# A change to a kernel

A Trainium2 kernel in raw Bass. Each change is traced through the code before it is run; then its result is given, and at the end why.

## The inputs

From the reference program:

~~~python
kernel_name = 'mk_xattn_ffn_d1_seqx_r4_475a6a'
~~~

The reference program's inputs, by name, type and shape:

~~~text
x: float32 [2, 512, 512]
ctx_2048: float32 [2, 1024, 512]
L0_xattn_q_w: float32 [512, 512]
L0_xattn_q_b: float32 [512]
L0_xattn_k_w: float32 [512, 512]
L0_xattn_k_b: float32 [512]
L0_xattn_v_w: float32 [512, 512]
L0_xattn_v_b: float32 [512]
L0_xattn_k_img_w: float32 [512, 512]
L0_xattn_k_img_b: float32 [512]
L0_xattn_v_img_w: float32 [512, 512]
L0_xattn_v_img_b: float32 [512]
L0_xattn_o_w: float32 [512, 512]
L0_xattn_o_b: float32 [512]
L0_xattn_norm_q_w: float32 [512]
L0_xattn_norm_k_w: float32 [512]
L0_xattn_norm_k_img_w: float32 [512]
L0_ffn_in_gamma: float32 [512]
L0_ffn_in_beta: float32 [512]
L0_ffn_agg_w: float32 [512, 512]
L0_ffn_agg_b: float32 [512]
L0_ffn_pn_gamma: float32 [512]
L0_ffn_pn_beta: float32 [512]
L0_ffn_d1_w: float32 [512, 2048]
L0_ffn_d1_b: float32 [2048]
L0_ffn_d2_w: float32 [2048, 512]
L0_ffn_d2_b: float32 [512]
L0_ffn_bc_w: float32 [512, 512]
L0_ffn_bc_b: float32 [512]
L0_ffn_gate_w: float32 [512, 512]
L0_ffn_gate_b: float32 [512]
L0_ffn_out_gamma: float32 [512]
L0_ffn_out_beta: float32 [512]
~~~

## The kernel

This version passes the check below. Parts that the changes do not touch are left out, as marked.

~~~python
from contextlib import ExitStack
import numpy as np
import concourse.bass as bass
from concourse import mybir
F32 = mybir.dt.float32
F32R = mybir.dt.float32r
ALU = mybir.AluOpType
ACT = mybir.ActivationFunctionType
AX = mybir.AxisListType
P = 128
D = 512
KC = D // P
NB = 2
TOK = 512
KEYS = 1024
IMG = 257
IMG_CHUNK = IMG // P
NH = 16
HD = D // NH
HPG = P // HD
NG = NH // HPG
QH = TOK // 2
# ... lines 23 to 29 stand in the diff
F_TAIL = 3
LEAD = 4
HID = 2048
K_STEPS = 4
CHUNKS = 2
EPS_LN = 1e-5
# ... lines 36 to 43 left out
def make_plan():
    plan = []
    add = lambda *e: plan.append(e)
    def proj(tile):
        kind = TILES[tile]
        for oc in range(KC):
            for piece in range(2 if kind[0] == 'k' and kind[2] == 0 else 1):
                add('proj', tile, oc, piece)
    def v(b, chunks):
        for c in chunks:
            if c == IMG_CHUNK:
# ... lines 55 to 57 left out
            add('vstore', b, c if c < IMG_CHUNK else c + 1)
    add('split', 0)
    add('xstat', 1)
    add('xnorm', 1)
    for n in range(4):
        add('xT', 1, n)
    add('split', 1)
    add('xstat', 0)
    add('xnorm', 0)
    proj(0)
    for n in range(4):
        add('xT', 0, n)
    add('split', 2)
    add('sumsq', 0)
    add('split', 3)
    proj(1)
    add('norm', 0)
    add('split', 4)
    proj(2)
    add('sumsq', 1)
    add('norm', 1)
    add('split', 5)
    add('split', 6)
    proj(3)
    add('sumsq', 2)
    add('norm', 2)
    v(0, range(0, 1))
    add('sumsq', 3)
    v(0, range(1, 4))
    add('norm', 3)
    add('split', 7)
    v(0, range(4, 8))
    add('split', 8)
# ... lines 91 to 93 left out
    add('sumsq', 4)
    add('norm', 4)
    v(1, range(0, 1))
    add('sumsq', 5)
    v(1, range(1, 4))
    add('norm', 5)
    v(1, range(4, 8))
    add('phase2')
# ... lines 102 to 106 left out
    extra, post = {}, {}
    def at(step, *e):
        extra.setdefault(step, []).append(e)
# ... lines 110 to 118 left out
    at(s + 3, 'ch_ln', 0)
    at(s + 3, 'ch_stat', 1)
    at(s + 4, 'ch_ln', 1)
    at(s + 5, 'ch_turn', 0)
    at(s + 6, 'ch_agg')
    at(s + 6, 'ch_stat', 2)
    s += 7
    for k in range(K_STEPS):
        at(s, 'ch_ln', 2 + k)
        at(s + 1, 'ch_turn', 1 + k)
        s = closed(s + 2)
        for kc in range(KC):
            at(s + kc // CHUNKS, 'ch_d1', k, kc)
# ... lines 132 to 135 left out
        for m in range(KC):
            at(s + m // CHUNKS, 'ch_d2', k, m)
# ... lines 138 to 141 left out
        s += 1
    at(s, 'ch_turn', 1 + K_STEPS)
    at(s + 1, 'ch_bc')
    at(s + 2, 'ch_spread', 0)
    at(s + 2, 'ch_spread', 1)
    s += 3
# ... lines 148 to 154 stand in the diff
                     (4, ('f_gate', f, 1)),
                     (5, ('f_exp', f)), (6, ('f_sig', f)), (8, ('f_stat2', f)), (9, ('f_out', f))):
            older = extra.setdefault(s + n, [])
            older.insert(1 if e == ('f_gate', f, 1) and older[:1] == [('f_gate', f, 0)] else 0, e)
        s += F_EVERY if s < 8 * NU else F_TAIL
# ... lines 160 to 166 stand in the diff
            extra.setdefault(s, []).insert(n if k == 3 else 0, ('o', k, n))
# ... lines 168 to 174 stand in the diff
            if r % 8 == 0 and r > 0 and r // 8 + 2 < NU:
                add('load', r // 8 + 2)
            if r % 8 == 1 and r // 8 + 1 < NU and r > 8:
                add('load_v', r // 8 + 1)
        if 1 <= r <= 8 * NU:
# ... lines 180 to 185 stand in the diff
        if r < 12:
            add('late', r)
        for e in extra.get(r, []):
            plan.append(e)
        if t < 8 * NU:
            add('S1', t)
        if t % 8 == 0 and t <= 8 * NU:
            add('shift', t // 8 - 1)
        plan += post.get(r, [])
    plan.insert(plan.index(('S1', 8)), ('maxes', 0))
    plan.insert(plan.index(('S1', 9)) + 1, ('shift', 0))
    return plan
TILES = [('q', 1), ('q', 0), ('k', 0, 0), ('k', 0, 1), ('k', 1, 0), ('k', 1, 1)]
SPLITS = ['wq', 'wki', 'wk', 'c00', 'c01', 'wvi', 'wv', 'c10', 'c11']
JOBS = {'xT': 'dve', 'proj': 'act', 'sumsq': 'act', 'v': 'act', 'vimg': 'act', 'shift': 'dve', 'o': 'dve',
        'ch_turn': 'dve', 'ch_agg': 'dve', 'ch_d1': 'dve', 'ch_hT': 'dve', 'ch_d2': 'dve', 'ch_sum': 'dve',
        'ch_bc': 'dve', 'ch_spread': 'dve', 'f_turn': 'act', 'f_gate': 'dve'}
PV_BANK = 3
SUM_BANK = 6
SHARED_BANK = 7
def build(nc, T, out):
    plan = make_plan()
    jobs = [e for e in plan if e[0] in JOBS and not (e[0] in ('ch_d1', 'ch_d2') and e[2] < KC - 1)
            and not (e[0] == 'f_gate' and e[2] == 0)]
    for n, e in enumerate(plan):
        if e[0] in ('ch_d1', 'ch_d2', 'f_gate') and e[2] == 0:
# ... lines 212 to 214 left out
    job_at = {e: n for n, e in enumerate(jobs)}
# ... lines 216 to 218 left out
    n_late = next(n for n, e in enumerate(jobs) if in_plan[e] > in_plan[('S1', 8 * NU - 1)] and e[0].startswith('f_'))
# ... lines 220 to 224 left out
    def before_in_bank(bank, n):
        return max((m for m in range(n) if bank_of[m] == bank), default=None)
    def pieces(tile):
        kind = TILES[tile]
        if kind[0] == 'q':
            return [('wq', 0, 512, 0, 512, QB, None)]
        if kind[2] == 1:
            return [('wk', 0, 512, 0, 512, KB, NK)]
        return [('wki', 0, IMG + 1, 0, IMG, KIB, NKI), ('wk', IMG - 1, 512, IMG, 512, KB, NK)]
    def unit(u):
        k = u // NG
        return 1 - k // NB, k % NB, u % NG
# ... lines 237 to 240 left out
    with ctx:
        base = (nc.sbuf_base + 63) // 64 * 64
        KB_ = 1024
        def sb(name, shape, dt, off):
            return nc.alloc_sbuf_tensor_at(name, shape, dt, offset=base + int(off))
        kst = sb("kst", [P, PAIRS, 2, KEYS], F32R, 0)
        qst = sb("qst", [P, PAIRS, 2, QH], F32R, 48 * KB_)
        o = 60 * KB_
        colp = sb("colp", [P, len(COLS), KC], F32, o); o += 256
        rows = sb("rows", [P, 4, D], F32, o); o += 8 * KB_
        chrow = sb("chrow", [P, D], F32, o); o += 2 * KB_
        d1b = sb("d1b", [P, D], F32, o)
        bcb0 = sb("bcb0", [P, D], F32, o); o += 2 * KB_
# ... lines 254 to 261 left out
        negt = sb("negt", [P, 2, 2, 2, HPG], F32, o); o += 128
        ones = sb("ones", [P, 3, HD], F32, o); o += 384
# ... lines 264 to 273 left out
        crow = sb("crow", [8, 2, QH], F32R, o); o += 2 * KB_
        assert o % 32 == 0
        arena = o
        o += 96 * KB_
        rest = o
        xin = sb("xin", [P, 8, D], F32, 0)
        raw = sb("raw", [P, 2, KC, D], F32, 16 * KB_)
        token_parts = [sb(f"tok{i}", [P, 2, KC, 512], F32R, arena + 16 * KB_ * i) for i in range(2)]
        w_at = {'wki': 2, 'wk': 3, 'wvi': 4, 'wv': 5, 'wq': 4}
        w_parts = {n: sb("p_" + n, [P, 2, KC, D], F32R, arena + 16 * KB_ * i) for n, i in w_at.items()}
        raw4 = sb("raw4", [P, 2, KC, 512], F32, 32 * KB_)
        sq4 = sb("sq4", [P, KC, 512], F32, rest)
        ind_in = sb("ind_in", [4, KEYS], F32, rest)
        ssum = sb("ssum", [P, 512], F32, rest + 8 * KB_)
        rt = sb("rt", [P, 2, 512], F32, rest + 10 * KB_)
        hl = sb("hl", [P, 2, 2, 512], F32R, rest + 14 * KB_)
        vbuf = sb("vbuf", [P, 2, D], F32, rest + 22 * KB_)
        ind = sb("ind", [4, KEYS], F32R, rest + 26 * KB_)
        d1 = sb("d1", [P, KC, HID], F32, arena)
# ... lines 293 to 302 stand in the diff
        hb = sb("hb", [P, D], F32, o + 4 * KB_)
        hT = sb("hT", [P, KC, P], F32, o + 6 * KB_)
        tT = sb("tT", [P, KC, 32], F32, o + 8 * KB_)
        x2e = sb("x2e", [P, 8 - XS, D], F32, arena)
        x2n = sb("x2n", [P, NX, D], F32, arena + 4 * KB_)
        wg = sb("wg", [P, KC, D], F32, arena + 64 * KB_)
        xTt = sb("xTt", [P, 2, KC, P], F32, arena + 12 * KB_)
        zt = sb("zt", [P, NX, D], F32, arena + 16 * KB_)
        attT = sb("attT", [P, NG, QH], F32, rest + 17 * KB_)
        bcb1 = sb("bcb1", [P, D], F32, rest + 21 * KB_)
        x2s = sb("x2s", [P, XS, D], F32, rest + 23 * KB_)
        def residual(f):
            return x2s[:, f, :] if f < XS else x2e[:, f - XS, :]
        psum = ctx.enter_context(nc.psum_tensor("psum", [P, 8, 512], F32))
        score2 = psum[:, 4:6, :].rearrange("p b n -> p (b n)")
        kscr = nc.dram_tensor("kscr", (2, NB, D, KEYS), F32).ap()
        qscr = nc.dram_tensor("qscr", (2, 2, D, NB * QH), F32).ap()
        vscr = nc.dram_tensor("vscr", (NB, CH + 1, P, D), F32).ap()
        def sem(name):
            return ctx.enter_context(nc.semaphore(name))
# ... lines 323 to 332 left out
        job_done = sem("job_done")
# ... lines 334 to 342 left out
        max_done = sem("max_done")
        negm_done = sem("negm_done")
        shift_loaded = [sem(f"shift_loaded{i}") for i in range(2)]
        s2_done = sem("s2_done")
        exp2_done = sem("exp2_done")
# ... lines 348 to 353 stand in the diff
        dve_order = sem("dve_order")
        pool_order = sem("pool_order")
        qw_ready = sem("qw_ready")
# ... lines 357 to 363 stand in the diff
        ch_rstd = sem("ch_rstd")
        ch_norm = sem("ch_norm")
        gelu_in = sem("gelu_in")
        gelu_done = sem("gelu_done")
        tb_ready = sem("tb_ready")
# ... lines 369 to 398 left out
        def _(sp):
            x_t = T['x'].rearrange("b (q p) d -> p b q d", p=P)
            def load_raw(i):
                name = SPLITS[i]
                if name[0] == 'w':
                    src = T[name].rearrange("(k p) n -> p k n", p=P)
                else:
                    c0 = int(name[1]) * KEYS + int(name[2]) * 512
                    src = T['ctxT'].rearrange("(k p) n -> p k n", p=P)[:, :, c0:c0 + 512]
# ... lines 408 to 415 left out
            def split(i):
# ... lines 417 to 419 left out
            def norm(tile):
                kind = TILES[tile]
                for oc in range(KC):
                    n = KC * tile + oc
                    if kind[0] == 'q':
                        dst = qscr[:, kind[1], oc * P:(oc + 1) * P, :]
                    else:
                        dst = kscr[:, kind[1], oc * P:(oc + 1) * P, 512 * kind[2]:512 * kind[2] + 512]
                    sp.wait_ge(norm_done, n + 1)
                    sp.dma_start(dst.rearrange("s p n -> p s n"), hl[:, n % 2].bitcast(F32)).then_inc(hl_stored[n % 2], 16)
            def vstore(b, c):
                i = (CH + 1) * b + c
                n = job_at[('vimg', b)] if c == IMG_CHUNK else job_at[('v', b, c - (c > IMG_CHUNK))]
                sp.wait_ge(emptied_by['act'], emptied(n)[1])
                sp.dma_start(vscr[b, c], vbuf[:, i % 2, :]).then_inc(v_stored[i % 2], 16)
            def load(u):
                h, b, g = unit(u)
                if u == 0:
# ... lines 438 to 441 left out
                    sp.wait_ge(job_done, job_at[('xT', 0, 3)] + 1)
# ... lines 443 to 446 left out
                for pp in range(2):
                    n = 2 * u + pp
                    slot = n % PAIRS
                    if n >= PAIRS:
                        sp.wait_ge(s2_done, 8 * ((n - PAIRS) // 2 + 1))
                    else:
                        for jj in range(2):
                            sp.dma_start(kst[96:100, slot, jj, :].bitcast(F32), ind[:, :].bitcast(F32)).then_inc(ind_placed, 16)
                    r0 = P * g + 64 * pp
                    for part, row in ((0, 0), (0, 32), (1, 64)):
                        src = kscr[part, b, r0:r0 + 64, :].rearrange("(j d) n -> d j n", d=HD)
                        sp.dma_start(kst[row:row + 32, slot].bitcast(F32), src).then_inc(pair_loaded[slot], 16)
                    for part, row in ((0, 0), (1, 32), (0, 64)):
                        src = qscr[part, h, r0:r0 + 64, b * QH:(b + 1) * QH].rearrange("(j d) n -> d j n", d=HD)
                        sp.dma_start(qst[row:row + 32, slot].bitcast(F32), src).then_inc(pair_loaded[slot], 16)
            def load_v(u):
                h, b, g = unit(u)
                if u == 0:
                    for s in range(2):
                        sp.wait_ge(v_stored[s], 16 * (CH + 1))
                    sp.wait_ge(job_done, last_k + 1)
                if u >= 2:
                    sp.wait_ge(pv_done, 8 * (u - 1))
                sp.dma_start(vring[:, u % 2], vscr[b, :, :, P * g:P * (g + 1)].rearrange("c p n -> p c n")).then_inc(v_loaded[u % 2], 16)
            def shift(u):
                sp.wait_ge(emptied_by['dve'], emptied(job_at[('shift', u)])[1])
                slot = pair_slot(u, 0)[0]
                for part in range(2):
                    row = 96 + 2 * part
                    sp.dma_start(qst[row:row + 2, slot:slot + 2].rearrange("s a b n -> s (a b) n").bitcast(F32),
# ... lines 477 to 482 left out
            def f_out(f):
                h, b, _ = unit(NG * (f // 2))
# ... lines 485 to 487 left out
            steps = {'split': split, 'norm': norm, 'vstore': vstore, 'load': load, 'load_v': load_v, 'shift': shift,
                     'ch_row': ch_row, 'f_out': f_out}
            for e in plan:
                if e[0] in steps:
                    steps[e[0]](*e[1:])
            sp.wait_ge(out_stored, 16 * 8)
        @block.tensor
        def _(pe):
            def open_bank(n):
                m = before_in_bank(bank_of[n], n)
                if n >= n_late and bank_of[n] != SHARED_BANK and m < n_first:
                    pe.wait_ge(max_done, 16 * NU)
                elif m is not None:
                    eng, count = emptied(m)
                    pe.wait_ge(emptied_by[eng], count)
                return psum[:, bank_of[n], :]
            def xT(h, n):
                job = job_at[('xT', h, n)]
                ps = open_bank(job)
# ... lines 507 to 509 left out
                for kc in range(KC):
                    mm = pe.transpose(ps[:, kc * P:(kc + 1) * P], xin[:, 4 * h + n, kc * P:(kc + 1) * P], ident[:, :])
                mm.then_inc(job_done, 1)
            def three_passes(ps, left, right):
                for kc in range(KC):
                    for a, b in ((0, 0), (0, 1), (1, 0)):
                        mm = pe.matmul(ps, left(a, kc), right(b, kc), start=(kc == 0 and a + b == 0), stop=(kc == KC - 1 and a == 1))
                return mm
            def proj(tile, oc, piece):
                kind = TILES[tile]
                w, c0, c1 = pieces(tile)[piece][:3]
                job = job_at[('proj', tile, oc, piece)]
                ps = open_bank(job)
                if oc == 0 and piece == 0:
                    if kind[0] == 'q':
                        pe.wait_ge(emptied_by['dve'], emptied(job_at[('xT', kind[1], 3)])[1])
                        pe.wait_ge(lo_done, i_split['wq'] + 1)
                    else:
                        pe.wait_ge(lo_done, max(i_split[tok_of[kind]], i_split['wk']) + 1)
                x = token_parts[1 - kind[1] if kind[0] == 'q' else kind[2]]
                wt = w_parts[w]
                three_passes(ps[:, 0:c1 - c0], lambda a, kc: wt[:, a, kc, oc * P:(oc + 1) * P],
                             lambda a, kc: x[:, a, kc, c0:c1]).then_inc(job_done, 1)
            def sumsq(tile):
                ps = open_bank(job_at[('sumsq', tile)])
# ... lines 535 to 537 left out
                pe.matmul(ps, inv_d[:, :].to_broadcast([P, P]), ssum[:, :], start=True, stop=True).then_inc(job_done, 1)
            def v_job(job, b, c, w):
                ps = open_bank(job)
# ... lines 541 to 545 left out
                three_passes(ps, lambda a, kc: x[:, a, kc, t0:t0 + P], lambda a, kc: wt[:, a, kc, :]).then_inc(job_done, 1)
            def v(b, c):
                v_job(job_at[('v', b, c)], b, c, 'wvi' if c < IMG_CHUNK else 'wv')
            def vimg(b):
                v_job(job_at[('vimg', b)], b, IMG_CHUNK, 'wvi')
            def bank_before_attention(bank):
                eng, count = emptied(before_in_bank(bank, n_first))
                pe.wait_ge(emptied_by[eng], count)
            def S1(t):
                u, s = t // 8, t % 8
                j, qt = s // 2, s % 2
                slot, jj, rnd = pair_slot(u, j)
                if s % 4 == 0:
                    pe.wait_ge(pair_loaded[slot], 96 * (rnd + 1))
                for half in range(2):
# ... lines 561 to 565 left out
                    pe.matmul(psum[:, n % 3, :], qst[0:96, slot, jj, qt * P:(qt + 1) * P],
                              kst[0:96, slot, jj, half * 512:(half + 1) * 512], start=True, stop=True).then_inc(s1_done, 1)
            def S2(r):
                u, c = r // 8, r % 8
                if r == 0:
                    pe.wait_ge(ind_placed, 16 * 2 * PAIRS)
                    bank_before_attention(4)
                    bank_before_attention(5)
                else:
# ... lines 575 to 583 stand in the diff
                u, c = r // 8, r % 8
                if c == 0:
                    pe.wait_ge(v_loaded[u % 2], 16 * (u // 2 + 1))
                    if u == 0:
                        bank_before_attention(PV_BANK)
                        bank_before_attention(SUM_BANK)
# ... lines 590 to 603 stand in the diff
                pe.wait_ge(negm_done, u + 1)
                for qt in range(2):
                    mm = pe.transpose(ps[0:8, qt * P:(qt + 1) * P], negm[:, u % 2, qt * 8:qt * 8 + 8], ident[:, :])
                mm.then_inc(job_done, 1)
            def o(k, n):
# ... lines 609 to 617 stand in the diff
                src = chx
                if i == 1 + K_STEPS:
                    pe.wait_ge(emptied_by['dve'], emptied(job_at[('ch_sum', K_STEPS - 1)])[1])
                    src = th
                else:
                    pe.wait_ge(ch_norm, i + 2)
                for kc in range(KC):
                    mm = pe.transpose(ps[:, kc * 32:(kc + 1) * 32], src[:, kc * P:(kc + 1) * P], ident[0:32, 0:32])
                mm.then_inc(job_done, 1)
            def thin(ps, w):
                for kc in range(KC):
                    mm = pe.matmul(ps[0:32, :], tT[:, kc, :], w[:, kc, :], start=(kc == 0), stop=(kc == KC - 1))
# ... lines 630 to 637 stand in the diff
                    open_bank(job_at[('ch_d1', k, KC - 1)])
                    if k == 0:
                        pe.wait_ge(late_loaded['d1'], 64)
                for j in range(4):
                    mm = pe.matmul(ps[32 * j:32 * j + 32, :], tT[:, kc, :], d1[:, kc, 512 * j:512 * (j + 1)],
                                   start=(kc == 0), stop=(kc == KC - 1))
                if kc == KC - 1:
                    mm.then_inc(job_done, 1)
            def ch_hT(k):
                ps = open_bank(job_at[('ch_hT', k)])
                pe.wait_ge(gelu_done, k + 1)
                for m in range(4):
                    mm = pe.transpose(ps[:, m * P:(m + 1) * P], hb[:, m * P:(m + 1) * P], ident[:, :])
                mm.then_inc(job_done, 1)
            def ch_d2(k, j):
                ps = psum[:, SHARED_BANK, :]
                if j == 0:
                    open_bank(job_at[('ch_d2', k, KC - 1)])
                    if k == 0:
                        pe.wait_ge(late_loaded['d2'], 64)
                for m in range(4):
                    mm = pe.matmul(ps[32 * m:32 * m + 32, :], hT[:, m, 32 * j:32 * j + 32], d2[:, 4 * j + m, :],
                                   start=(j == 0), stop=(j == 3))
                if j == KC - 1:
                    mm.then_inc(job_done, 1)
            def ch_sum(k):
                ps = open_bank(job_at[('ch_sum', k)])
# ... lines 665 to 672 stand in the diff
                pe.matmul(ps, ident[0:32, b:b + 1].to_broadcast([32, P]), chx[:, :], start=True, stop=True).then_inc(job_done, 1)
            def f_turn(f):
                ps = open_bank(job_at[('f_turn', f)])
                pe.wait_ge(x2n_done, f + 1)
                for kc in range(KC):
                    mm = pe.transpose(ps[:, kc * P:(kc + 1) * P], x2n[:, f % NX, kc * P:(kc + 1) * P], ident[:, :])
                mm.then_inc(job_done, 1)
            def f_gate(f, half):
                ps = psum[:, bank_of[job_at[('f_gate', f, 1)]], :]
                if half == 0:
                    open_bank(job_at[('f_gate', f, 1)])
                    pe.wait_ge(emptied_by['act'], emptied(job_at[('f_turn', f)])[1])
                    if f == 0:
                        pe.wait_ge(late_loaded['wg'], 16)
                for kc in (2 * half, 2 * half + 1):
                    mm = pe.matmul(ps, xTt[:, f % 2, kc, :], wg[:, kc, :], start=(kc == 0), stop=(kc == KC - 1))
                if half == 1:
                    mm.then_inc(job_done, 1)
            steps = {'xT': xT, 'proj': proj, 'sumsq': sumsq, 'v': v, 'vimg': vimg, 'S1': S1, 'S2': S2, 'PV': PV,
                     'shift': shift, 'o': o, 'ch_turn': ch_turn, 'ch_agg': ch_agg, 'ch_d1': ch_d1, 'ch_hT': ch_hT,
                     'ch_d2': ch_d2, 'ch_sum': ch_sum, 'ch_bc': ch_bc, 'ch_spread': ch_spread, 'f_turn': f_turn,
                     'f_gate': f_gate}
            for e in plan:
                if e[0] in steps:
                    steps[e[0]](*e[1:])
        @block.scalar
        def _(act):
            for dst, src in ((colp[:], T['cols']), (ident[:, :], T['ident']), (sel[:, :], T['sel'])):
                act.dma_start(dst, src).then_inc(const_loaded, 16)
            act.dma_start(ind_in[:, :], T['ind']).then_inc(const_loaded, 16)
            for i, n in enumerate(('d2_b', 'agg_b', 'bc_b')):
                act.dma_start(chrow[32 * i:32 * i + 32, :], T[n].partition_broadcast(32)).then_inc(const_loaded, 16)
            for j in range(4):
                act.dma_start(d1b[32 * j:32 * j + 32, :], T['d1_b'][512 * j:512 * (j + 1)].partition_broadcast(32)).then_inc(const_loaded, 16)
            act.dma_start(rows[:, 0:2, :], T['rows'][0:2].partition_broadcast(P)).then_inc(const_loaded, 16)
            act.dma_start(rows[:, 2:4, :], T['rows'][2:4].partition_broadcast(P)).then_inc(const_loaded, 16)
# ... lines 709 to 716 left out
            def split(i):
                name = SPLITS[i]
                act.wait_ge(raw_loaded[i % 2], 16 * (i // 2 + 1))
                if name in split_after:
                    act.wait_ge(job_done, split_after[name] + 1)
                dst = w_parts[name] if name[0] == 'w' else token_parts[int(name[2])]
                act.activation(dst[:, 0], raw[:, i % 2], ACT.Copy).then_inc(hi_done, 1)
            def xstat(h):
                act.wait_ge(x_mean, 2 - h)
                rstd(rs[:, 4 * h:4 * h + 4], mv[:, 4 * h:4 * h + 4, 1], epsln[:, 0:1]).then_inc(x_rstd, 1)
            def proj(tile, oc, piece):
                _, c0, _, k0, k1, bias, _ = pieces(tile)[piece]
# ... lines 729 to 736 left out
                act.wait_ge(job_done, job + 1)
                src = psum[:, bank_of[job], k0 - c0:k1 - c0]
                b = colp[:, bias, oc:oc + 1]
                act.activation(raw4[:, tile % 2, oc, k0:k1], src, ACT.Identity, bias=b)
                act.activation(sq4[:, oc, k0:k1], src, ACT.Square, bias=b).then_inc(emptied_by['act'], 1)
            def sumsq(tile):
                job = job_at[('sumsq', tile)]
                if tile >= 2:
                    act.wait_ge(norm_done, KC * (tile - 1))
                act.wait_ge(job_done, job + 1)
                r = rt[:, tile % 2, :]
                n = emptied(job)[1]
                act.activation(r, psum[:, bank_of[job], :], ACT.Ln, bias=epsf[:, 0:1]).then_inc(emptied_by['act'], 1)
                act.wait_ge(emptied_by['act'], n)
                act.activation(r, r, ACT.Exp, scale=-0.5).then_inc(rms_done, 1)
            def fill_vbuf(i, job, scale):
                if i >= 2:
                    act.wait_ge(v_stored[i % 2], 16 * (i // 2))
                act.wait_ge(job_done, job + 1)
                act.activation(vbuf[:, i % 2, :], psum[:, bank_of[job], :], ACT.Copy, scale=scale).then_inc(emptied_by['act'], 1)
            def v(b, c):
                fill_vbuf((CH + 1) * b + c + (c >= IMG_CHUNK), job_at[('v', b, c)], mask[:, 1:2] if c == IMG_CHUNK else 1.0)
            def vimg(b):
                fill_vbuf((CH + 1) * b + IMG_CHUNK, job_at[('vimg', b)], mask[:, 0:1])
# ... lines 761 to 767 stand in the diff
                if u >= 1:
                    act.wait_ge(attn_done, u)
                act.copy(pvc[:].rearrange("p s n -> p (s n)"), psum[:, PV_BANK, :]).then_inc(pv_emptied, 1)
                r = rsum[:].rearrange("p s n -> p (s n)")
                act.activation(r, psum[:, SUM_BANK, :], ACT.Ln).then_inc(pv_emptied, 1)
                act.wait_ge(pv_emptied, 2 * (u + 1))
                act.activation(r, r, ACT.Exp, scale=-1.0).then_inc(rsum_done, 1)
# ... lines 775 to 784 left out
            def f_turn(f):
                job = job_at[('f_turn', f)]
                act.wait_ge(job_done, job + 1)
                act.copy(xTt[:, f % 2].rearrange("p k n -> p (k n)"), psum[:, bank_of[job], :]).then_inc(emptied_by['act'], 1)
# ... lines 789 to 803 left out
            steps = {'split': split, 'xstat': xstat, 'proj': proj, 'sumsq': sumsq, 'v': v, 'vimg': vimg, 'attn': attn,
                     'S2': S2, 'ch_rstd': ch_rstd_of, 'ch_gelu': ch_gelu, 'f_stat': f_stat, 'f_turn': f_turn,
                     'f_exp': f_exp, 'f_sig': f_sig, 'f_stat2': f_stat2}
            for e in plan:
                if e[0] in steps:
                    steps[e[0]](*e[1:])
        @block.vector
        def _(dve):
# ... lines 812 to 819 left out
            dve.memset(ones[:, 0, :], 1.0)
            dve.memset(ones[:, 1, :], 0.0)
            link(dve.memset(ones[:, 2, :], 1.0))
            dve.memset(mask[0:1, 0:1], 1.0)
            dve.memset(mask[0:1, 1:2], 0.0)
            dve.memset(ones[0:1, 1, :], 1.0)
            link(dve.memset(ones[0:1, 2, :], 0.0))
            dve.memset(epsf[:, :], EPS)
            dve.memset(inv_d[:, :], 1.0 / D).then_inc(ones_ready, 1)
# ... lines 829 to 832 left out
            def stats(src, st, mean_var):
                link(dve.bn_stats(st, src))
                return dve.bn_aggr(mean_var, st)
            def split(i):
# ... lines 837 to 840 left out
            def xstat(h):
# ... lines 842 to 849 left out
            def xnorm(h):
# ... lines 851 to 856 left out
            def xT(h, n):
                job = job_at[('xT', h, n)]
                dve.wait_ge(job_done, job + 1)
                src = psum[:, bank_of[job], :].rearrange("p (k n) -> p k n", k=KC)
# ... lines 861 to 864 left out
            def norm(tile):
                kind = TILES[tile]
                dve.wait_ge(rms_done, tile + 1)
                for oc in range(KC):
                    n = KC * tile + oc
                    x = raw4[:, tile % 2, oc, :]
                    for _, _, _, k0, k1, _, w in pieces(tile):
                        wcol = qw[:, oc:oc + 1] if w is None else colp[:, w, oc:oc + 1]
                        ins = dve.scalar_tensor_tensor(x[:, k0:k1], x[:, k0:k1], wcol, rt[:, tile % 2, k0:k1], ALU.mult, ALU.mult)
# ... lines 874 to 878 left out
            def S1(t):
# ... lines 880 to 882 left out
                for half in range(2):
                    n = 2 * t + half
                    dve.wait_ge(s1_done, n + 1)
                    if half == 0:
                        dve.tensor_reduce(neg, psum[:, n % 3, 0:IMG], AX.X, ALU.max, negate=True)
                    k0 = IMG if half == 0 else 0
                    dve.tensor_reduce(negt[:, u % 2, qt, half, j:j + 1], psum[:, n % 3, k0:512], AX.X, ALU.max, negate=True)\
                       .then_inc(max_done, 1)
            def maxes(u):
                dve.wait_ge(max_done, 16 * (u + 1))
# ... lines 893 to 899 stand in the diff
                    dve.wait_ge(job_done, job_at[('o', u // NG - 1, 1)] + 1)
                dve.tensor_tensor(pvc[:], pvc[:], rsum[:], ALU.mult).then_inc(attn_mult, 1)
                dve.wait_ge(attn_mult, u + 1)
                dve.scalar_tensor_tensor(attT[:, g, :], pvc[:, 0, :], vbias[:, g:g + 1], pvc[:, 1, :], ALU.add, ALU.add)\
                   .then_inc(attn_done, 1)
            def shift(u):
# ... lines 906 to 908 left out
                dve.wait_ge(job_done, job + 1)
                src = psum[0:8, bank_of[job], 0:QH]
                link(dve.tensor_copy(crow[:, 0, :], src))
                dve.tensor_tensor(crow[:, 1, :], src, crow[:, 0, :], ALU.subtract).then_inc(emptied_by['dve'], 1)
            def o(k, n):
                job = job_at[('o', k, n)]
                f = 2 * k + n
                dve.wait_ge(res_ready, f + 1)
                dve.wait_ge(job_done, job + 1)
                dve.tensor_tensor(residual(f), psum[:, bank_of[job], :], residual(f), ALU.add).then_inc(emptied_by['dve'], 1)
            def ch_stat(i):
# ... lines 920 to 922 left out
                elif i == 1:
                    dve.wait_ge(ch_norm, 1)
                else:
                    job = job_at[('ch_agg',)] if i == 2 else job_at[('ch_sum', i - 3)]
                    dve.wait_ge(emptied_by['dve'], emptied(job)[1])
                stats(src[:, :], cst[0:32, :], cmv[0:32, :]).then_inc(ch_stats, 1)
            def ch_ln(i):
                src = chx if i < 2 else th
                dve.wait_ge(ch_stats, i + 1)
                dve.wait_ge(ch_rstd, i + 1)
                dve.tensor_scalar(chx[:, :], src[:, :], cmv[0:32, 0:1], crs[0:32, 0:1], ALU.subtract, ALU.mult).then_inc(ch_norm, 1)
            def ch_turn(i):
                job = job_at[('ch_turn', i)]
                dve.wait_ge(job_done, job + 1)
                for kc in range(KC):
                    src = psum[:, bank_of[job], kc * 32:(kc + 1) * 32]
# ... lines 939 to 944 left out
            def ch_agg():
                job = job_at[('ch_agg',)]
                dve.wait_ge(job_done, job + 1)
                dve.tensor_tensor(th[:, :], psum[0:32, bank_of[job], :], chrow[32:64, :], ALU.add).then_inc(emptied_by['dve'], 1)
            def ch_d1(k, kc):
                if kc < KC - 1:
                    return
                job = job_at[('ch_d1', k, KC - 1)]
                dve.wait_ge(job_done, job + 1)
                dve.tensor_tensor(hb[:, :], psum[:, bank_of[job], :], d1b[:, :], ALU.add).then_inc(gelu_in, 1)
                dve.wait_ge(gelu_in, k + 1)
                dve.engine_nop().then_inc(emptied_by['dve'], 1)
            def ch_hT(k):
                job = job_at[('ch_hT', k)]
                dve.wait_ge(job_done, job + 1)
                dve.tensor_copy(hT[:].rearrange("p k n -> p (k n)"), psum[:, bank_of[job], :]).then_inc(emptied_by['dve'], 1)
            def ch_d2(k, j):
                if j < KC - 1:
                    return
                job = job_at[('ch_d2', k, KC - 1)]
                dve.wait_ge(job_done, job + 1)
                dve.tensor_copy(hb[:, :], psum[:, bank_of[job], :]).then_inc(emptied_by['dve'], 1)
            def ch_sum(k):
                job = job_at[('ch_sum', k)]
                dve.wait_ge(tb_ready, k + 1)
                dve.wait_ge(job_done, job + 1)
                dve.tensor_tensor(th[:, :], psum[0:32, bank_of[job], :], th[:, :], ALU.add).then_inc(emptied_by['dve'], 1)
            def ch_bc():
                job = job_at[('ch_bc',)]
                dve.wait_ge(job_done, job + 1)
                dve.tensor_tensor(chx[:, :], psum[0:32, bank_of[job], :], chrow[64:96, :], ALU.add).then_inc(emptied_by['dve'], 1)
            def ch_spread(b):
                job = job_at[('ch_spread', b)]
                dve.wait_ge(job_done, job + 1)
                dve.tensor_copy((bcb0, bcb1)[b][:, :], psum[:, bank_of[job], :]).then_inc(emptied_by['dve'], 1)
# ... lines 980 to 982 left out
            def f_norm(f):
# ... lines 984 to 989 left out
            def f_gate(f, half):
# ... lines 991 to 995 left out
                dve.wait_ge(job_done, job + 1)
                z = zt[:, f % NX, :]
                dve.tensor_tensor(z, psum[:, bank_of[job], :], rows[:, R_GATE, :], ALU.add).then_inc(emptied_by['dve'], 1)
# ... lines 999 to 1003 left out
            def f_out(f):
                z = zt[:, f % NX, :]
                dve.wait_ge(f_stats, f_stat_count[('f_stat2', f)])
                dve.wait_ge(f_rstd, f_stat_count[('f_stat2', f)])
                dve.wait_ge(x2b_ready, f + 1)
# ... lines 1009 to 1015 stand in the diff
                     'f_stat2': f_stat2, 'f_out': f_out}
            for e in plan:
                if e[0] in steps:
                    steps[e[0]](*e[1:])
        @block.gpsimd
        def _(pool):
# ... lines 1022 to 1026 left out
            def sumsq(tile):
                pool.wait_ge(emptied_by['act'], emptied(job_at[('proj', tile, KC - 1, len(pieces(tile)) - 1)])[1])
                if tile >= 1:
                    pool.wait_ge(job_done, job_at[('sumsq', tile - 1)] + 1)
                link(pool.tensor_tensor(ssum[:, :], sq4[:, 0, :], sq4[:, 1, :], ALU.add))
                link(pool.tensor_tensor(ssum[:, :], ssum[:, :], sq4[:, 2, :], ALU.add))
                pool.tensor_tensor(ssum[:, :], ssum[:, :], sq4[:, 3, :], ALU.add).then_inc(sumsq_added, 1)
            def load_res(f):
                h, b, _ = unit(NG * (f // 2))
                pool.dma_start(residual(f), T['x'][b, (2 * h + f % 2) * P:(2 * h + f % 2 + 1) * P, :]).then_inc(res_loaded, 16)
# ... lines 1037 to 1042 stand in the diff
                pool.wait_ge(job_done, job_at[('ch_d2', K_STEPS - 1, KC - 1)] + 1)
                pool.dma_start(wg[:], T['wg'].rearrange("(k p) n -> p k n", p=P)).then_inc(late_loaded['wg'], 16)
                pool.wait_ge(res_loaded, 16 * 8)
                for f in range(XS, 8):
                    add_o_bias(f)
            def phase2():
                pool.wait_ge(job_done, last_v + 1)
                for s in range(2):
                    pool.wait_ge(hl_stored[s], stores_of(6))
                    pool.wait_ge(v_stored[s], 16 * (CH + 1))
# ... lines 1053 to 1067 stand in the diff
                    pool.dma_start(d1[:, kc, :], T['d1'][kc * P:(kc + 1) * P, :]).then_inc(late_loaded['d1'], 16)
                elif i < 11:
                    c = 4 * (i - 7)
                    pool.dma_start(d2[:, c:c + 4, :], T['d2'][c * P:(c + 4) * P, :].rearrange("(k p) n -> p k n", p=P))\
                        .then_inc(late_loaded['d2'], 16)
                else:
                    pool.wait_ge(max_done, 48)
                    pool.memset(chx[:, :], 0.0).then_inc(chx_zero, 1)
            def ch_d1(k, kc):
                if kc > 0:
# ... lines 1078 to 1086 stand in the diff
            def f_sig(f):
                h, b, _ = unit(NG * (f // 2))
                z = zt[:, f % NX, :]
                pool.wait_ge(gate_done, f + 1)
                if f < 2:
# ... lines 1092 to 1098 stand in the diff
                    steps[e[0]](*e[1:])
def kernel(**inputs):
    import concourse.bacc as bacc
    from concourse.bass_utils import run_bass_kernel_spmd
    get = lambda n: np.asarray(inputs[n])
# ... lines 1104 to 1107 left out
    host = {
        'x': get('x'),
        'ctxT': get('ctx_2048').reshape(NB * KEYS, D).T,
        'wq': get('L0_xattn_q_w').T, 'wk': get('L0_xattn_k_w').T, 'wki': get('L0_xattn_k_img_w').T,
        'wv': get('L0_xattn_v_w').T, 'wvi': get('L0_xattn_v_img_w').T, 'wo': get('L0_xattn_o_w').T,
        'wg': get('L0_ffn_gate_w'), 'agg': get('L0_ffn_agg_w'), 'bc': get('L0_ffn_bc_w'),
        'd1': get('L0_ffn_d1_w'), 'd2': get('L0_ffn_d2_w'),
        'cols': np.stack([get(n).reshape(KC, P).T for n in COLS], axis=1),
# ... lines 1116 to 1122 left out
    T = {n: nc.dram_tensor(n, a.shape, F32, kind="ExternalInput").ap() for n, a in arrays.items()}
    out = nc.dram_tensor("out", (NB, TOK, D), F32, kind="ExternalOutput").ap()
    build(nc, T, out)
    r = run_bass_kernel_spmd(nc, [arrays], core_ids=[0])
    return r.results[0]["out"]
~~~

## The check

Each version is built for the chip and then run in the instruction-level simulator with its race detector on. The run must end, and the outputs must be finite and agree with the reference within bounds. A version can fail by a data race, a semaphore race, a deadlock, NaN or inf, wrong values, a read of memory that it has not written, or a refusal by the build. The simulator fills memory that was never written with NaN and refuses most reads of bytes that still belong to an earlier tile. The race detector takes semaphore waits and drains, with what follows from them, as order. Queue order serves between TensorE's matmuls and transposes, except in the row-tile case below; on another engine it does not order a compute instruction's write after an earlier compute instruction's read, whatever the distance. It also counts as data races, when nothing orders them, two engines on one PSUM bank and 32-partition quadrant, reads included; two matmuls from different row tiles of one tiling mode into one bank and quadrant; and two Pool instructions in which different Q7 cores both read or both write the same 16 partitions, the cores being counted from each operand's start partition. A wait on an engine's compute instruction covers its earlier compute instructions. Most reads of SBUF or PSUM bytes last written under another tensor's name are refused, padding included.

## Change 1, to the kernel above

~~~diff
--- before.py
+++ after.py
@@ -23,7 +23,9 @@
 NU = 2 * NB * NG
 CH = KEYS // P
 PAIRS = 6
-NP = 2
+NP = 3
+ORDER = (3, 4, 5, 6, 7, 2, 0, 1)
+N_ADDED = 5
 NX = 4
 XS = 6
 F_EVERY = 3
@@ -148,7 +150,7 @@
     at(s, 'res2')
     for f in range(8):
         if f >= 6:
-            s = max(s, 8 * NU)
+            s = max(s, 8 * NU + 1)
         while (s + 4 + ahead) % 8 == 1 and s + 4 < 8 * NU:
             s += 1
         for n, e in ((0, ('f_stat', f)), (1, ('f_norm', f)), (2, ('f_turn', f)), (3, ('f_gate', f, 0)),
@@ -160,7 +162,7 @@
     cut = {s for s, es in extra.items() for e in es if e[0] in ('ch_d1', 'ch_d2', 'f_gate') and e[2] > 0
            and not any(x[:2] == e[:2] and x[2] == 0 for x in es)}
     for k in range(4):
-        s = 8 * NG * (k + 1) + (1 if k < 3 else 0)
+        s = 8 * NG * (k + 1) + 1
         for n in range(2):
             while s in cut:
                 s += 1
@@ -168,7 +170,7 @@
             s += 1 if k < 3 else 0
     for t in range(ahead):
         add('S1', t)
-    last = max(max(extra), 8 * NU)
+    last = max(max(extra), 8 * NU + 1)
     for r in range(last + 1):
         if r < 8 * NU:
             add('S2', r)
@@ -180,6 +182,8 @@
             add('PV', r - 1)
             if r % 8 == 0:
                 add('attn', r // 8 - 1)
+        if r % 8 == 1 and r > 8:
+            add('weigh', r // 8 - 1)
         t = r + ahead
         if t % 8 == 0 and t // 8 <= NU:
             add('maxes', t // 8 - 1)
@@ -293,10 +297,10 @@
         vring = sb("vring", [P, 2, CH + 1, P], F32, arena + 32 * KB_)
         pvc = sb("pvc", [P, 2, QH], F32, arena + 41 * KB_)
         rsum = sb("rsum", [P, 2, QH], F32, arena + 43 * KB_)
-        wo = sb("wo", [P, KC, D], F32, arena + 48 * KB_)
-        aggbc = sb("aggbc", [P, KC, D], F32, arena + 56 * KB_)
+        prob = sb("prob", [P, NP, HPG * QH], F32, arena + 45 * KB_)
+        added = sb("added", [P, HPG * QH], F32, arena + 57 * KB_)
         d2 = sb("d2", [P, HID // P, D], F32, arena + 64 * KB_)
-        prob = sb("prob", [P, NP, HPG * QH], F32, rest)
+        wbuf = sb("wbuf", [P, KC, D], F32, rest)
         o = rest + 8 * KB_
         chx = sb("chx", [32, D], F32, o)
         th = sb("th", [32, D], F32, o + 2 * KB_)
@@ -348,6 +352,7 @@
         pv_done = sem("pv_done")
         pv_emptied = sem("pv_emptied")
         rsum_done = sem("rsum_done")
+        added_done = sem("added_done")
         attn_mult = sem("attn_mult")
         attn_done = sem("attn_done")
         act_order = sem("act_order")
@@ -357,7 +362,8 @@
         ones_ready = sem("ones_ready")
         res_loaded = sem("res_loaded")
         res_ready = sem("res_ready")
-        late_loaded = {n: sem("loaded_" + n) for n in ('wo', 'wg', 'agg', 'd1', 'd2', 'bc')}
+        late_loaded = {n: sem("loaded_" + n) for n in ('wg', 'd1', 'd2')}
+        w_loaded = sem("w_loaded")
         chx_zero = sem("chx_zero")
         row_loaded = sem("row_loaded")
         ch_stats = sem("ch_stats")
@@ -575,9 +581,10 @@
                     pe.wait_ge(exp2_done, r)
                 if c == 0:
                     pe.wait_ge(shift_loaded[u % 2], 16 * 2 * (u // 2 + 1))
+                k0 = ORDER[c] * P
                 for j in range(HPG):
                     slot, jj, _ = pair_slot(u, j)
-                    mm = pe.matmul(score2[:, j * QH:(j + 1) * QH], kst[0:100, slot, jj, c * P:(c + 1) * P],
+                    mm = pe.matmul(score2[:, j * QH:(j + 1) * QH], kst[0:100, slot, jj, k0:k0 + P],
                                    qst[0:100, slot, jj, :], start=True, stop=True)
                 mm.then_inc(s2_done, 1)
             def PV(r):
@@ -590,14 +597,25 @@
                     else:
                         pe.wait_ge(pv_emptied, 2 * u)
                 pe.wait_ge(exp2_done, r + 1)
-                parts = ((c, 0, 0),) if c < IMG_CHUNK else ((c, 1, 0), (c + 1, 2, 1)) if c == IMG_CHUNK else ((c + 1, 0, 1),)
-                for vc, kind, st in parts:
-                    first, last = vc in (0, IMG_CHUNK + 1), vc in (IMG_CHUNK, CH)
-                    for bank in (PV_BANK, SUM_BANK):
-                        for j in range(HPG):
-                            left = vring[:, u % 2, vc, 32 * j:32 * j + 32] if bank == PV_BANK else ones[:, kind, :]
-                            mm = pe.matmul(psum[32 * j:32 * j + 32, bank, st * QH:(st + 1) * QH], left,
-                                           prob[:, r % NP, j * QH:(j + 1) * QH], start=first, stop=last)
+                k = ORDER[c]
+                for vc, st in ((k + 1, 1),) if k > IMG_CHUNK else ((3, 1), (2, 0)) if k == IMG_CHUNK else ((k, 0),):
+                    for j in range(HPG):
+                        mm = pe.matmul(psum[32 * j:32 * j + 32, PV_BANK, st * QH:(st + 1) * QH], vring[:, u % 2, vc, 32 * j:32 * j + 32],
+                                       prob[:, r % NP, j * QH:(j + 1) * QH], start=(vc in (ORDER[0] + 1, 2)), stop=(vc in (3, ORDER[-1])))
+                def add_sum(kind, source, st, first, last):
+                    for j in range(HPG):
+                        mm = pe.matmul(psum[32 * j:32 * j + 32, SUM_BANK, st * QH:(st + 1) * QH], ones[:, kind, :],
+                                       source[:, j * QH:(j + 1) * QH], start=first, stop=last)
+                    return mm
+                if c == N_ADDED:
+                    mm = add_sum(2, prob[:, r % NP, :], 1, True, False)
+                elif c == N_ADDED + 1:
+                    pe.wait_ge(added_done, (N_ADDED - 1) * (u + 1))
+                    add_sum(0, added, 1, False, True)
+                    add_sum(1, prob[:, (r - 1) % NP, :], 0, True, False)
+                    mm = add_sum(0, prob[:, r % NP, :], 0, False, False)
+                elif c == N_ADDED + 2:
+                    mm = add_sum(0, prob[:, r % NP, :], 0, False, True)
                 mm.then_inc(pv_done, 1)
             def shift(u):
                 ps = open_bank(job_at[('shift', u)])
@@ -609,9 +627,11 @@
                 ps = open_bank(job_at[('o', k, n)])
                 pe.wait_ge(attn_done, NG * (k + 1))
                 if k == 0:
-                    pe.wait_ge(late_loaded['wo'], 16)
+                    pe.wait_ge(w_loaded, 16)
+                elif n == 0 and k >= 2:
+                    pe.wait_ge(w_loaded, 16 * (2 * k - 1))
                 for g in range(NG):
-                    mm = pe.matmul(ps, attT[:, g, n * P:(n + 1) * P], wo[:, g, :], start=(g == 0), stop=(g == NG - 1))
+                    mm = pe.matmul(ps, attT[:, g, n * P:(n + 1) * P], wbuf[:, g, :], start=(g == 0), stop=(g == NG - 1))
                 mm.then_inc(job_done, 1)
             def ch_turn(i):
                 ps = open_bank(job_at[('ch_turn', i)])
@@ -630,8 +650,8 @@
                 mm.then_inc(job_done, 1)
             def ch_agg():
                 ps = open_bank(job_at[('ch_agg',)])
-                pe.wait_ge(late_loaded['agg'], 16)
-                thin(ps, aggbc)
+                pe.wait_ge(w_loaded, 16 * 2)
+                thin(ps, wbuf)
             def ch_d1(k, kc):
                 ps = psum[:, SHARED_BANK, :]
                 if kc == 0:
@@ -665,8 +685,8 @@
                 pe.matmul(ps[0:32, :], sel[:, :], hb[:, :], start=True, stop=True).then_inc(job_done, 1)
             def ch_bc():
                 ps = open_bank(job_at[('ch_bc',)])
-                pe.wait_ge(late_loaded['bc'], 16)
-                thin(ps, aggbc)
+                pe.wait_ge(w_loaded, 16 * 4)
+                thin(ps, wbuf)
             def ch_spread(b):
                 ps = open_bank(job_at[('ch_spread', b)])
                 pe.wait_ge(emptied_by['dve'], emptied(job_at[('ch_bc',)])[1])
@@ -761,7 +781,10 @@
             def S2(r):
                 act.wait_ge(s2_done, r + 1)
                 if r >= NP:
-                    act.wait_ge(pv_done, r - NP + 1)
+                    u, c = (r - NP) // 8, (r - NP) % 8
+                    act.wait_ge(pv_done, r - NP + 1 + (c == N_ADDED))
+                    if c < N_ADDED:
+                        act.wait_ge(added_done, (N_ADDED - 1) * u + max(c, 1))
                 act.activation(prob[:, r % NP, :], score2, ACT.Exp).then_inc(exp2_done, 1)
             def attn(u):
                 act.wait_ge(pv_done, 8 * (u + 1))
@@ -893,7 +916,7 @@
                 both = negt[:, u % 2]
                 dve.tensor_tensor(negm[:, u % 2, :].rearrange("p (q s j) -> p q s j", q=2, s=2)[:, :, 1, :], both[:, :, 0, :], both[:, :, 1, :],
                                   ALU.min).then_inc(negm_done, 1)
-            def attn(u):
+            def weigh(u):
                 g = u % NG
                 dve.wait_ge(rsum_done, u + 1)
                 if u >= NG and g == 0:
@@ -1009,7 +1032,7 @@
                 link(dve.tensor_scalar(z, z, fmv[:, f % 2, 1, 0:1], frs[:, f % 2, 1:2], ALU.subtract, ALU.mult))
                 link(dve.tensor_tensor(z, z, rows[:, R_OG, :], ALU.mult))
                 dve.tensor_tensor(residual(f), z, residual(f), ALU.add).then_inc(out_ready, 1)
-            steps = {'split': split, 'xstat': xstat, 'xnorm': xnorm, 'xT': xT, 'norm': norm, 'S1': S1, 'maxes': maxes, 'attn': attn,
+            steps = {'split': split, 'xstat': xstat, 'xnorm': xnorm, 'xT': xT, 'norm': norm, 'S1': S1, 'maxes': maxes, 'weigh': weigh,
                      'shift': shift, 'o': o, 'ch_stat': ch_stat, 'ch_ln': ch_ln, 'ch_turn': ch_turn, 'ch_agg': ch_agg,
                      'ch_d1': ch_d1, 'ch_hT': ch_hT, 'ch_d2': ch_d2, 'ch_sum': ch_sum, 'ch_bc': ch_bc,
                      'ch_spread': ch_spread, 'f_stat': f_stat, 'f_norm': f_norm, 'f_gate': f_gate,
@@ -1037,6 +1060,7 @@
             def add_o_bias(f):
                 pool.tensor_tensor(residual(f), residual(f), rows[:, R_O, :], ALU.add).then_inc(res_ready, 1)
             def res2():
+                load_w(4)
                 pool.wait_ge(job_done, job_at[('ch_d1', K_STEPS - 1, KC - 1)] + 1)
                 for f in range(XS, 8):
                     load_res(f)
@@ -1053,15 +1077,35 @@
                 pool.wait_ge(ind_placed, 16 * 2 * PAIRS)
                 for f in range(XS):
                     load_res(f)
-                pool.dma_start(wo[:], T['wo'].rearrange("(k p) n -> p k n", p=P)).then_inc(late_loaded['wo'], 16)
+                load_w(0)
+            def load_w(i):
+                name, reader = (('wo', None), ('agg', ('o', 1, 1)), ('wo', ('ch_agg',)), ('bc', ('o', 2, 1)), ('wo', ('ch_bc',)))[i]
+                if reader:
+                    pool.wait_ge(job_done, job_at[reader] + 1)
+                pool.dma_start(wbuf[:], T[name].rearrange("(k p) n -> p k n", p=P)).then_inc(w_loaded, 16)
+            def o(k, n):
+                if (k, n) == (1, 1):
+                    load_w(1)
+                elif (k, n) == (2, 1):
+                    load_w(3)
+            def PV(r):
+                u, c = r // 8, r % 8
+                if not 1 <= c < N_ADDED:
+                    return
+                pool.wait_ge(exp2_done, r + 1)
+                if c == 1:
+                    if u >= 1:
+                        pool.wait_ge(pv_done, 8 * u)
+                    pool.tensor_tensor(added[:, :], prob[:, (r - 1) % NP, :], prob[:, r % NP, :], ALU.add).then_inc(added_done, 1)
+                else:
+                    pool.wait_ge(added_done, (N_ADDED - 1) * u + c - 1)
+                    pool.tensor_tensor(added[:, :], added[:, :], prob[:, r % NP, :], ALU.add).then_inc(added_done, 1)
             def late(i):
                 if i == 0:
                     pool.wait_ge(res_loaded, 16 * XS)
                     for f in range(XS):
                         add_o_bias(f)
-                elif i == 1:
-                    pool.dma_start(aggbc[:], T['agg'].rearrange("(k p) n -> p k n", p=P)).then_inc(late_loaded['agg'], 16)
-                elif i == 2:
+                elif i < 3:
                     pass
                 elif i < 7:
                     kc = i - 3
@@ -1078,9 +1122,9 @@
                     return
                 pool.wait_ge(ch_norm, 3 + k)
                 pool.tensor_tensor(th[:, :], th[:, :], chrow[0:32, :], ALU.add).then_inc(tb_ready, 1)
-            def ch_d2(k, j):
-                if k == 0 and j == 0:
-                    pool.dma_start(aggbc[:], T['bc'].rearrange("(k p) n -> p k n", p=P)).then_inc(late_loaded['bc'], 16)
+            def ch_ln(i):
+                if i == 2:
+                    load_w(2)
             def f_norm(f):
                 pool.wait_ge(x2n_done, f + 1)
                 pool.tensor_tensor(residual(f), residual(f), rows[:, R_OB, :], ALU.add).then_inc(x2b_ready, 1)
@@ -1092,7 +1136,7 @@
                     pool.wait_ge(emptied_by['dve'], emptied(job_at[('ch_spread', 1)])[1])
                 link(pool.tensor_tensor(z, z, (bcb0, bcb1)[b][:, :], ALU.mult))
                 pool.tensor_tensor(z, z, x2n[:, f % NX, :], ALU.add).then_inc(mix_done, 1)
-            steps = {'sumsq': sumsq, 'phase2': phase2, 'late': late, 'res2': res2, 'ch_d1': ch_d1, 'ch_d2': ch_d2, 'f_norm': f_norm,
+            steps = {'sumsq': sumsq, 'phase2': phase2, 'late': late, 'res2': res2, 'ch_d1': ch_d1, 'ch_ln': ch_ln, 'o': o, 'PV': PV, 'f_norm': f_norm,
                      'f_sig': f_sig}
             for e in plan:
                 if e[0] in steps:
~~~

### Trace

1. Hunks in order.
 - Constants: NP 2→3, new ORDER and N_ADDED=5.
 - Plan: f≥6 starts no earlier than round 129. o(3,·) moves to round 129 or later. `last` becomes at least 129. A `weigh` step is added at r%8==1, r>8.
 - Buffers: prob moves to arena+45K, added goes to arena+57K, and wbuf at rest replaces wo and aggbc.
 - Semaphores: added_done and w_loaded are new; the wo, agg and bc ones go.
 - PE: S2 key chunks are permuted. PV is reordered. SUM_BANK is fed from added and three prob chunks. o, ch_agg and ch_bc read wbuf.
 - ACT: the S2 waits change.
 - DVE: attn becomes weigh.
 - Pool: load_w(0..4), PV adds, an `o` step and a `ch_ln` step; the aggbc loads go.

2. Space, in KiB from arena: d1 0–32, vring 32–41 (2·9·128·4 = 9216 B), pvc 41–43, rsum 43–45, prob 45–57 (3·4096 B), added 57–61, d2 64–96. No overlap among these. wbuf is rest 0–8 and chx starts at rest+8. The late tensors x2e, x2n, xTt and zt end at 24, and wg is 64–72. Total growth is nil.

3. Earlier owners of these bytes. prob and added lie over p_wki (32–48) and p_wk (48–64), last read by the projections. exp(0) waits `s2_done`, which covers earlier PE instructions, and the first pool add waits exp2_done ≥ 2. wbuf lies over sq4 and ind_in. load_w(0) sits in phase2 behind `job_done, last_v + 1`. The last v(1,·) job follows sumsq 5, whose matmul reads ssum built from sq4, so its readers are done. Every read is of bytes written whole under the new name.

4. PV by hand, u=0.
 - c=0: k=3, vc=4, st 1, start. c=1..4: vc 5..8.
 - c=5: k=2, vc=3 st 1 with stop for all j, then vc=2 st 0 with start.
 - c=6: vc=0. c=7: vc=1, stop.

 The vc=2 start clears has_written over the bank and quadrant, as the Trainium skill's PSUM page says of first_mm. Does that hurt the st 1 half? Its last matmul is already issued, and matmuls complete in order; only bits are cleared. V indices match the old ones: chunk k>2 uses k+1, and chunk 2 uses 2 and 3.

5. SUM_BANK. c=5: kind 2, st 1, start. c=6: added into st 1 with stop, then kind 1 of prob(r−1) into st 0 with start, then kind 0 of prob(r). c=7: kind 0, stop. added holds c=0..4, that is chunks 3..7. St 1 gets chunks 3..7 plus chunk 2 without its row 0. St 0 gets that row 0 plus chunks 0 and 1. The sums are right, and the second start comes after st 1 ends. Reuse of both banks waits `pv_emptied, 2 * u` at c=0. mm is bound at every c.

6. Pool adds: c=1 adds slots r−1 and r, then c=2,3,4, four increments per unit. The c≥2 wait 4u+c−1 orders the read after write; at c=2, u=0 it is 1. Does c=1 of u+1 overwrite added under PE's read? It waits pv_done 8(u+1), after the c=6 read. Operands are fp32 SBUF, legal on Pool, all 128 partitions with the same core split.

7. prob reuse: exp(r) overwrites slot r−3.
 - Old c=0: pv_done r−2 and added_done 4u+1, the add that reads both c=0 and c=1.
 - Old c=1: also 4u+1. c=4: 4u+4.
 - Old c=5: read again at c=6, and the wait is `+ (c == N_ADDED)`, so PV(c=6) is done. c=6 and 7: only PE reads them.

 For r=8, r−3=5: pv_done ≥ 7. PV(6) is in round 7, before S2(8). No race.

8. Does the Pool, now on the critical path, block? late(11) waits max_done 48, which needs S1(23). Pool adds for r=11,12 stand behind it. exp(14) needs added_done 7, the add for r=11, so PE stops at S2(15). S1 is issued by then through 14+ahead. The value of ahead is in left-out lines. However, maxes(0) is inserted before S1(8), and shift(0) right after S1(9); shift(0) must precede S2(0), so ahead ≥ 10 and S1(23) falls in round 13 or earlier. S1 for unit 2 uses pairs 4 and 5, which need no s2_done. The wait is met.

9. Other pool waits: the add waits exp2_done from an earlier plan step. load_w(1) waits o(1,1) in its own step, which PE issues without Pool work later than that. load_w(2), at ch_ln 2, follows ch_agg (s+6 against s+7).

10. wbuf sequence: wo (16), agg (32), wo (48), bc (64), wo (80). Readers: o(0) 16, ch_agg 32, o(2,0) 16·3, ch_bc 64, o(3,0) 16·5. Each load waits on the last reader of the previous content, and that reader follows a wait on the preceding count, so DMA increments are never mixed. Needed plan order: o(1,1) < ch_agg < ch_ln 2 < o(2,0), o(2,1) < ch_bc < res2 < o(3,0). The o rounds are 33, 65, 97, and 129 or later. The chain's start is left out. Tokens of half h=1 come in k=0,1, and ch_row takes its rows from there by the look of the order, so ch_agg would fall in the seventies. Four steps of roughly eight to ten rounds would put ch_bc past 98. That fits but cannot be proved.

11. weigh. u=3 at round 33 precedes extras, so o(0,0) finds attn_done 4. weigh(4) at 41 waits o(0,1) at about 34. weigh(15) at 129 runs before o(3,0). ACT attn(u) waits attn_done u from round 8u+1, earlier than 8(u+1). The 129 round exists through `last`.

12. o(3) against f: is f_stat(6), no earlier than 129, ahead of o(3)? The inserts at 0 and 1 put o first, unless 129 is in cut, meaning an f starts at 125. The start of the f series is left out; the old code had the same shape at 128. Open, not shown.

13. Weighing: the riskiest access is exp overwriting a prob slot still read by Pool and by the delayed c=6 matmul; `act.wait_ge(added_done, (N_ADDED - 1) * u + max(c, 1))` and the +1 on pv_done close it. The residual risk is a deadlock from plan order in the unseen rounds. The forecast is a pass.

Verdict before the run: it passes the check (chance of passing: 80 in 100).

### Result

The version deadlocked.

~~~text
DeadlockException: Deadlock detected!
simulate(): machine quiescent with 32 timeline(s) still parked — deadlock:
  core 0 I-4020: parked on SemWait { wait: SyncWait { sync_type: semaphore, id: 164, ant_name: Some("x2n_done"), wait_mode: sem_ge_imm, wait_value: Some(8), wait_reg: None }, receive_overhead_ns: 29 }
  core 0 I-4964: parked on SemWait { wait: SyncWait { sync_type: semaphore, id: 162, ant_name: Some("f_stats"), wait_mode: sem_ge_imm, wait_value: Some(13), wait_reg: None }, receive_overhead_ns: 8 }
[cut]
~~~

## Trying a fix

The two printed waits are for `x2n_done` 8 and `f_stats` 13. `x2n_done` 8 belongs to `f=7`, likely PE in `f_turn(7)`; `f_stats` 13 is likely ACT's wait for `f_stat(7)`. Both need DVE progress. The added line `if r % 8 == 1 and r > 8:` has no upper bound. `f_stat(7)` starts at round 132 or later, so `f_out(7)` makes `last` at least 141. Round 137 therefore adds `weigh(16)`, although NU is 16 and units end at 15. That step waits for `rsum_done` 17, but ACT's `attn` runs 16 times. DVE parks there for ever, likely just before `f_stat(7)`. The repair must end `weigh` at round 8 * NU + 1 = 129, `weigh(15)`. Bounding the plan removes the false unit at its source. The neighbouring plan steps already carry such bounds.

~~~diff
--- before.py
+++ after.py
@@ -183,5 +183,5 @@
             if r % 8 == 0:
                 add('attn', r // 8 - 1)
-        if r % 8 == 1 and r > 8:
+        if r % 8 == 1 and 8 < r <= 8 * NU + 1:
             add('weigh', r // 8 - 1)
         t = r + ahead
~~~

The plan now holds exactly 16 `weigh` steps, rounds 9 to 129, matching the 16 increments of `rsum_done`. `weigh(15)` still stands before `o(3,0)`, so `attn_done` reaches 16. No count, buffer or other order changes. The parked waits belong to the last `f`, so the earlier waits of the weight chain were likely met. What remains is a race or wrong value in the tail that the deadlock hid; that risk looks small. Chance of passing: 88 in 100.

The patched version passed the check.

The run confirms that the bounded `weigh` ends the deadlock; the patched version was not run on a chip. The patch cures the fault, adds no wait and gives up no overlap or part of the change. The run does not settle which engines printed the two waits, that `f_stats` 13 belongs to `f=7`, or that the Vector engine stopped just before `f_stat(7)`. Round 132 is only a lower bound for `f_stat(7)`, and a stop in round 137 before it needs it to be planned in round 137 or later; those "likely" readings rest partly on left-out lines. The printed lines show no second place to mend.

## Why change 1 failed

A wait for at least a count must not ask for more than its producers supply. The rule here is one `weigh` per ACT `attn`, since only that step raises `rsum_done`. Before the change, the Vector and ACT `attn` steps both came from one plan entry under `if 1 <= r <= 8 * NU:`, so they could not differ in number. A wait that nothing satisfies is a hang by the code, and the Trainium skill's page on debugging hangs lists unsatisfiable waits as a cause. A chip would hang too (not run).

The trace in hindsight. Step 11 stopped short. It wrote "weigh(15) at 129 runs before o(3,0)" and "The 129 round exists through `last`"; both hold, but it never asked whether a later round also has `r % 8 == 1`. Step 1 had copied "at r%8==1, r>8" without asking for an upper bound. The printed `(9, ('f_out', f))`, `s = max(s, 8 * NU + 1)` and `F_TAIL = 3` were enough to find the later match.

No step weighed that `weigh` had left the guard under which the Vector `attn` used to be planned.

Step 13 placed the deadlock risk in "plan order in the unseen rounds". The fault needed no unseen line. The prob, added and wbuf checks in steps 5 to 7 and 10 name no fault; the patched version keeps those lines.

To carry over. When a plan step moves out of a round-bounded block into a loop that runs on for a tail, list every round its new condition matches up to the loop's real end, and count its waits against the producer's total increments.
